# FFN tail in split float32r behind a run-time test of the weights' low bits, with the exact float32 tail as the other branch

A Trainium2 kernel in Tile, reviewed for correctness before it was run.

## The reference

~~~python
import numpy as np
import jax
import jax.numpy as jnp
def _softmax(x, axis=-1):
    return jax.nn.softmax(x, axis=axis)
def _gelu(x):
    return jax.nn.gelu(x, approximate=True)
def _silu(x):
    return jax.nn.silu(x)
def _sigmoid(x):
    return jax.nn.sigmoid(x)
def _layernorm(x, axis=-1, eps=1e-05):
    m = jnp.mean(x, axis=axis, keepdims=True)
    v = jnp.var(x, axis=axis, keepdims=True)
    return (x - m) / jnp.sqrt(v + eps)
def _scatter_add(tgt, idx, src, axis=0):
    return tgt.at[idx].add(src)
def _segment_sum(src, seg, n):
    return jax.ops.segment_sum(src, seg, n)
kernel_name = 'mk_gnn_ffn_d1_gnn_r8_61fc6c'
def setup_inputs(seed: int=0):
    np.random.seed(seed)
    _w = jnp.asarray
    def _rec_inputs():
        import jax
        import jax.numpy as jnp
        _gk = jax.random.key(seed)
        x = -0.0005963 + 1.001 * jax.random.normal(jax.random.fold_in(_gk, 1), (384, 1024), jnp.float32)
        src = jax.random.randint(jax.random.fold_in(_gk, 2), (12288,), 0, 384, jnp.int32)
        dst = jnp.minimum((384 * jax.random.uniform(jax.random.fold_in(_gk, 3), (12288,)) ** 2.0).astype(jnp.int32), 3071)
        _o = jnp.argsort(dst, stable=True)
        src = src[_o]
        dst = dst[_o]
        edge_type_5 = jax.random.randint(jax.random.fold_in(_gk, 12), (12288,), 0, 5, jnp.int32)
        return (x, src, dst, edge_type_5)
    x, src, dst, edge_type_5 = _rec_inputs()
    def _L0_gnn_setup():
        import jax, jax.numpy as jnp
        import numpy as np
        N = 384
        E = 12288
        IN_F = 1024
        OUT_F = 1024
        H = 16
        D = OUT_F // H
        NUM_ETYPES = 4
        def _build_mask(edge_index, edge_type, edge_type_weights, dtype):
            src, dst = (edge_index[0], edge_index[1])
            w = jax.nn.softplus(edge_type_weights)
            mask = jnp.full((N, N), -jnp.inf, dtype=dtype)
            mask = mask.at[src, dst].set(w[edge_type - 1])
            diag = jnp.diagonal(mask)
            idx = jnp.arange(N)
            mask = mask.at[idx, idx].set(jnp.where(jnp.isneginf(diag), w[3], diag))
            return mask
        key = jax.random.key(seed)
        ks = jax.random.split(key, 20)
        p = lambda k, shape: jax.random.normal(k, shape, dtype=jnp.float32) * 0.02
        return {'x': jax.random.normal(ks[0], (N, IN_F), dtype=jnp.float32), 'edge_index': jax.random.randint(ks[1], (2, E), 0, N), 'edge_type': jax.random.randint(ks[2], (E,), 1, NUM_ETYPES + 1), 'edge_type_weights': jnp.ones((NUM_ETYPES,), jnp.float32) + 0.1 * jax.random.normal(ks[3], (NUM_ETYPES,), dtype=jnp.float32), 'wq': p(ks[4], (OUT_F, IN_F)), 'bq': p(ks[5], (OUT_F,)), 'wk': p(ks[6], (OUT_F, IN_F)), 'bk': p(ks[7], (OUT_F,)), 'wv': p(ks[8], (OUT_F, IN_F)), 'bv': p(ks[9], (OUT_F,)), 'wiq': p(ks[10], (OUT_F, OUT_F)), 'biq': p(ks[11], (OUT_F,)), 'wik': p(ks[12], (OUT_F, OUT_F)), 'bik': p(ks[13], (OUT_F,)), 'wiv': p(ks[14], (OUT_F, OUT_F)), 'biv': p(ks[15], (OUT_F,)), 'wo': p(ks[16], (OUT_F, OUT_F)), 'bo': p(ks[17], (OUT_F,))}
    _L0_gnn_all = _L0_gnn_setup()
    _L0_gnn_in = {k: v for k, v in _L0_gnn_all.items() if k in ('edge_type_weights', 'wq', 'bq', 'wk', 'bk', 'wv', 'bv', 'wiq', 'biq', 'wik', 'bik', 'wiv', 'biv', 'wo', 'bo')}
    del _L0_gnn_all
    def _L0_ffn_setup():
        import jax, jax.numpy as jnp
        import numpy as np
        D_IN, D_HID = (1024, 512)
        def _ternary(key, shape):
            return jax.random.randint(key, shape, -1, 2).astype(jnp.float32)
        def _tlin(x, w, s):
            return jnp.einsum('bsi,oi->bso', x, w) * s
        key = jax.random.key(seed)
        ks = jax.random.split(key, 12)
        inv = lambda fan: 1.0 / np.sqrt(fan).astype(np.float32)
        return {'x': jax.random.normal(ks[0], (4, 256, D_IN), dtype=jnp.float32), 'w1_w': _ternary(ks[1], (D_HID, D_IN)), 'w1_s': jax.random.uniform(ks[2], (D_HID,), dtype=jnp.float32) * inv(D_IN), 'w2_w': _ternary(ks[3], (D_HID, D_IN)), 'w2_s': jax.random.uniform(ks[4], (D_HID,), dtype=jnp.float32) * inv(D_IN), 'h1_w': _ternary(ks[5], (D_HID, D_HID)), 'h1_s': jax.random.uniform(ks[6], (D_HID,), dtype=jnp.float32) * inv(D_HID), 'h2_w': _ternary(ks[7], (D_HID, D_HID)), 'h2_s': jax.random.uniform(ks[8], (D_HID,), dtype=jnp.float32) * inv(D_HID), 'w3_w': _ternary(ks[9], (D_IN, D_HID)), 'w3_s': jax.random.uniform(ks[10], (D_IN,), dtype=jnp.float32) * inv(D_HID)}
    _L0_ffn_all = _L0_ffn_setup()
    _L0_ffn_in = {k: v for k, v in _L0_ffn_all.items() if k in ('w1_w', 'w1_s', 'w2_w', 'w2_s', 'h1_w', 'h1_s', 'h2_w', 'h2_s', 'w3_w', 'w3_s')}
    del _L0_ffn_all
    return {'x': x, 'src': src, 'dst': dst, 'edge_type_5': edge_type_5, 'L0_gnn_edge_type_weights': _L0_gnn_in['edge_type_weights'], 'L0_gnn_wq': _L0_gnn_in['wq'], 'L0_gnn_bq': _L0_gnn_in['bq'], 'L0_gnn_wk': _L0_gnn_in['wk'], 'L0_gnn_bk': _L0_gnn_in['bk'], 'L0_gnn_wv': _L0_gnn_in['wv'], 'L0_gnn_bv': _L0_gnn_in['bv'], 'L0_gnn_wiq': _L0_gnn_in['wiq'], 'L0_gnn_biq': _L0_gnn_in['biq'], 'L0_gnn_wik': _L0_gnn_in['wik'], 'L0_gnn_bik': _L0_gnn_in['bik'], 'L0_gnn_wiv': _L0_gnn_in['wiv'], 'L0_gnn_biv': _L0_gnn_in['biv'], 'L0_gnn_wo': _L0_gnn_in['wo'], 'L0_gnn_bo': _L0_gnn_in['bo'], 'L0_ffn_w1_w': _L0_ffn_in['w1_w'], 'L0_ffn_w1_s': _L0_ffn_in['w1_s'], 'L0_ffn_w2_w': _L0_ffn_in['w2_w'], 'L0_ffn_w2_s': _L0_ffn_in['w2_s'], 'L0_ffn_h1_w': _L0_ffn_in['h1_w'], 'L0_ffn_h1_s': _L0_ffn_in['h1_s'], 'L0_ffn_h2_w': _L0_ffn_in['h2_w'], 'L0_ffn_h2_s': _L0_ffn_in['h2_s'], 'L0_ffn_w3_w': _L0_ffn_in['w3_w'], 'L0_ffn_w3_s': _L0_ffn_in['w3_s']}
def reference(x, src, dst, edge_type_5, L0_gnn_edge_type_weights, L0_gnn_wq, L0_gnn_bq, L0_gnn_wk, L0_gnn_bk, L0_gnn_wv, L0_gnn_bv, L0_gnn_wiq, L0_gnn_biq, L0_gnn_wik, L0_gnn_bik, L0_gnn_wiv, L0_gnn_biv, L0_gnn_wo, L0_gnn_bo, L0_ffn_w1_w, L0_ffn_w1_s, L0_ffn_w2_w, L0_ffn_w2_s, L0_ffn_h1_w, L0_ffn_h1_s, L0_ffn_h2_w, L0_ffn_h2_s, L0_ffn_w3_w, L0_ffn_w3_s):
    import jax
    import jax.numpy as jnp
    def _L0_gnn_ref(x, edge_index, edge_type, edge_type_weights, wq, bq, wk, bk, wv, bv, wiq, biq, wik, bik, wiv, biv, wo, bo):
        import jax, jax.numpy as jnp
        import numpy as np
        N = 384
        E = 12288
        IN_F = 1024
        OUT_F = 1024
        H = 16
        D = OUT_F // H
        NUM_ETYPES = 4
        def _build_mask(edge_index, edge_type, edge_type_weights, dtype):
            src, dst = (edge_index[0], edge_index[1])
            w = jax.nn.softplus(edge_type_weights)
            mask = jnp.full((N, N), -jnp.inf, dtype=dtype)
            mask = mask.at[src, dst].set(w[edge_type - 1])
            diag = jnp.diagonal(mask)
            idx = jnp.arange(N)
            mask = mask.at[idx, idx].set(jnp.where(jnp.isneginf(diag), w[3], diag))
            return mask
        q = x @ wq.T + bq
        k = x @ wk.T + bk
        v = x @ wv.T + bv
        q2 = (q @ wiq.T + biq).reshape(N, H, D).transpose(1, 0, 2)
        k2 = (k @ wik.T + bik).reshape(N, H, D).transpose(1, 0, 2)
        v2 = (v @ wiv.T + biv).reshape(N, H, D).transpose(1, 0, 2)
        mask = _build_mask(edge_index, edge_type, edge_type_weights, x.dtype)
        scale = 1.0 / np.sqrt(D).astype(np.float32)
        scores = jnp.einsum('hnd,hmd->hnm', q2, k2) * scale + mask[None]
        attn = jax.nn.softmax(scores, axis=-1)
        out = jnp.einsum('hnm,hmd->hnd', attn, v2)
        out = out.transpose(1, 0, 2).reshape(N, OUT_F)
        return out @ wo.T + bo
    def _L0_ffn_ref(x, w1_w, w1_s, w2_w, w2_s, h1_w, h1_s, h2_w, h2_s, w3_w, w3_s):
        import jax, jax.numpy as jnp
        import numpy as np
        D_IN, D_HID = (1024, 512)
        def _ternary(key, shape):
            return jax.random.randint(key, shape, -1, 2).astype(jnp.float32)
        def _tlin(x, w, s):
            return jnp.einsum('bsi,oi->bso', x, w) * s
        h = jax.nn.silu(_tlin(x, w1_w, w1_s)) * _tlin(x, w2_w, w2_s)
        h = jax.nn.gelu(_tlin(h, h1_w, h1_s), approximate=False)
        h = jax.nn.gelu(_tlin(h, h2_w, h2_s), approximate=False)
        return _tlin(h, w3_w, w3_s)
    edge_index = jnp.stack([src, dst])
    x = x + _L0_gnn_ref(_layernorm(x, axis=-1), edge_index, edge_type_5, L0_gnn_edge_type_weights, L0_gnn_wq, L0_gnn_bq, L0_gnn_wk, L0_gnn_bk, L0_gnn_wv, L0_gnn_bv, L0_gnn_wiq, L0_gnn_biq, L0_gnn_wik, L0_gnn_bik, L0_gnn_wiv, L0_gnn_biv, L0_gnn_wo, L0_gnn_bo)
    x = x + _L0_ffn_ref(_layernorm(x, axis=-1)[None], L0_ffn_w1_w, L0_ffn_w1_s, L0_ffn_w2_w, L0_ffn_w2_s, L0_ffn_h1_w, L0_ffn_h1_s, L0_ffn_h2_w, L0_ffn_h2_s, L0_ffn_w3_w, L0_ffn_w3_s)[0]
    return x
_drawn_inputs = setup_inputs
def setup_inputs(seed=0):
    import zlib
    import numpy as np
    out = dict(_drawn_inputs(seed))
    spreads = {}
    factors = {}
    for name, (base, spread) in spreads.items():
        noise = np.random.default_rng([zlib.crc32(name.encode()), seed]).standard_normal(out[name].shape)
        drawn = base * np.exp(spread * noise) if base else spread * noise
        out[name] = jnp.asarray(drawn.astype(out[name].dtype))
    for name, factor in factors.items():
        out[name] = (out[name] * factor).astype(out[name].dtype)
    return out
~~~

## The kernel before

This version passed the check below.

~~~python
from contextlib import ExitStack
import concourse.bass as bass
import concourse.tile as tile
from concourse import mybir
from concourse.masks import make_identity
from concourse._compat import with_exitstack
FP = mybir.dt.float32
BF = mybir.dt.bfloat16
HF = mybir.dt.float16
I32 = mybir.dt.int32
AF = mybir.ActivationFunctionType
ALU = mybir.AluOpType
N = 384
F = 1024
FH = 512
E = 12288
H = 16
D = 64
P = 128
NT = N // P
KF = F // P
KH = FH // P
NCOL = E // P
DEEP = 2
CHUNK = 8
CELLS = N * N
EPS = 1e-5
FAR = 1e30
BQ, BK, BV, BIQ, BIK, W1S, W2S, H1S, H2S = 0, 8, 16, 24, 32, 40, 44, 48, 52
NVEC = 56
@with_exitstack
def gnn_ffn_kernel(ctx: ExitStack, tc: tile.TileContext, x, edges, etw, vecs, rows,
                   wq, wiq, wk, wik, wv, wiv, wo, w1, w2, h1, h2, w3, out):
    nc = tc.nc
    const = ctx.enter_context(tc.tile_pool(name="const", bufs=1))
    wpool = ctx.enter_context(tc.tile_pool(name="weights", bufs=4))
    act = ctx.enter_context(tc.tile_pool(name="act", bufs=1))
    stage = ctx.enter_context(tc.tile_pool(name="stage", bufs=2))
    small = ctx.enter_context(tc.tile_pool(name="small", bufs=4))
    ps_mm = ctx.enter_context(tc.tile_pool(name="ps_mm", bufs=3, space=bass.MemoryType.PSUM))
    engines = mybir.EngineType
    order = ctx.enter_context(ExitStack())
    order.enter_context(tc.manual_schedule(
        engines={engines.SP, engines.Activation, engines.DVE, engines.PE}))
    wt = const.tile([P, 4], FP, name="wt")
    nc.scalar.dma_start(wt, bass.AP(tensor=etw.tensor, offset=etw.offset, ap=[[0, P], [1, 4]]))
    ed = const.tile([P, 3, NCOL], I32, name="ed")
    nc.scalar.dma_start(ed, edges)
    xs = act.tile([P, NT, F], FP, name="xs")
    for t in range(NT):
        nc.sync.dma_start(xs[:, t, :], x[t * P:(t + 1) * P, :])
    vec = const.tile([P, NVEC], FP, name="vec")
    nc.scalar.dma_start(vec, vecs)
    row = const.tile([P, 3, F], FP, name="row")
    def load_rows():
        nc.sync.dma_start(row, bass.AP(tensor=rows.tensor, offset=rows.offset,
                                       ap=[[0, P], [F, 3], [1, F]]))
    def load_w(name, parts):
        w = wpool.tile([P, 8 * FH], FP, tag="w", name=name)
        views, at = [], 0
        for src, c0, c1 in parts:
            k, n = src.shape[0] // P, c1 - c0
            v = w[:, at:at + k * n].rearrange("p (k n) -> p k n", k=k)
            tc.keep_in_program_order(
                nc.sync.dma_start(v, src[:, c0:c1].rearrange("(k p) n -> p k n", p=P)))
            views.append(v)
            at += k * n
        return views
    ident = const.tile([P, P], FP, name="ident")
    make_identity(nc, ident)
    eps = const.tile([P, 1], FP, name="eps")
    nc.vector.memset(eps, EPS)
    negw = const.tile([P, 4], FP, name="negw")
    biqs = const.tile([P, KF], FP, name="biqs")
    nmask = const.tile([P, NT, N], FP, name="nmask")
    def moments(t):
        st = small.tile([P, 2, 6], FP, name="st")
        for i in range(2):
            nc.vector.bn_stats(st[:, i, :], xs[:, t, i * FH:(i + 1) * FH])
        mv = small.tile([P, 2], FP, name="mv")
        nc.vector.bn_aggr(mv, st.rearrange("p a b -> p (a b)"))
        sd = small.tile([P, 1], FP, name="sd")
        nc.scalar.activation(sd, mv[:, 1:2], AF.Sqrt, bias=eps, scale=1.0)
        rs = small.tile([P, 1], FP, name="rs")
        nc.vector.reciprocal(rs, sd)
        mr = small.tile([P, 1], FP, name="mr")
        nc.vector.scalar_tensor_tensor(mr, mv[:, 0:1], -1.0, rs, op0=ALU.mult, op1=ALU.mult)
        return mv, rs, mr
    def layernorm_T(t):
        mv, rs, mr = moments(t)
        xn = stage.tile([P, F], FP, tag="stage", name="xn")
        nc.vector.tensor_scalar(xn[:, :FH], xs[:, t, :FH], mv[:, 0:1], rs,
                                op0=ALU.subtract, op1=ALU.mult)
        nc.scalar.activation(xn[:, FH:], xs[:, t, FH:], AF.Identity, bias=mr, scale=rs)
        return xn
    def transpose_in(xn, t, dst):
        for g in range(2):
            pt = ps_mm.tile([P, 4, P], FP, tag="mm", name="pt")
            for i in range(4):
                k = 4 * g + i
                nc.tensor.transpose(pt[:, i, :], xn[:, k * P:(k + 1) * P], ident)
            nc.scalar.copy(dst[:, 4 * g:4 * g + 4, t * P:(t + 1) * P], pt)
    def matmul_T(w, src, o):
        nk = w.shape[1]
        ps = ps_mm.tile([P, 512], FP, tag="mm", name="ps")
        for k in range(nk):
            nc.tensor.matmul(ps[:, :N], lhsT=w[:, k, o * P:(o + 1) * P], rhs=src[:, k, :],
                             start=(k == 0), stop=(k == nk - 1))
        return ps[:, :N]
    def matmul_R(w, src, t):
        nk = w.shape[1]
        ps = ps_mm.tile([P, 512], FP, tag="mm", name="ps")
        for k in range(nk):
            nc.tensor.matmul(ps[:, :w.shape[2]], lhsT=src[:, k, t * P:(t + 1) * P], rhs=w[:, k, :],
                             start=(k == 0), stop=(k == nk - 1))
        return ps[:, :w.shape[2]]
    halves = lambda name, w: [(f"{name}{i}", [(w, i * FH, (i + 1) * FH)]) for i in range(2)]
    plan = (halves("wq", wq) + halves("wiq", wiq) + halves("wv", wv) + halves("wiv", wiv)
            + halves("wk", wk) + halves("wik", wik) + halves("wo", wo)
            + [("w1", [(w1, 0, FH)]), ("w2", [(w2, 0, FH)]),
               ("h12", [(h1, 0, FH), (h2, 0, FH)]), ("w3", [(w3, 0, F)])])
    queue = []
    def prefetch():
        if plan:
            queue.append(load_w(*plan.pop(0)))
    prefetch()
    q2T = act.tile([P, KF, N], FP, name="q2T")
    k2T = act.tile([P, KF, N], FP, name="k2T")
    v2 = act.tile([P, NT, F], FP, name="v2")
    xT = act.tile([P, KF, N], FP, tag="xT", name="xT")
    with tc.tile_pool(name="edge", bufs=1) as ep, tc.tile_pool(name="krow", bufs=2) as krp, \
            tc.tile_pool(name="table", bufs=1, space=bass.MemoryType.DRAM) as dram:
        tab = dram.tile([CELLS + DEEP * P, 1], FP, name="tab")
        keyd = dram.tile([NCOL, P], FP, name="keyd")
        nc.gpsimd.memset(nmask, 0.0)
        for t in range(NT):
            nc.gpsimd.affine_select(nmask[:, t, :], nmask[:, t, :], pattern=[[1, N]], base=-t * P,
                                    channel_multiplier=-1, compare_op=ALU.not_equal, fill=1.0)
        jp = ep.tile([P, DEEP * P], I32, name="jp")
        nc.gpsimd.iota(jp, pattern=[[1, DEEP * P]], base=0, channel_multiplier=-1)
        spare = ep.tile([P, CHUNK], FP, name="spare")
        nc.gpsimd.iota(spare, pattern=[[0, CHUNK // DEEP], [P, DEEP]], base=CELLS,
                       channel_multiplier=1, allow_small_or_imprecise_dtypes=True)
        sp = ep.tile([P, 4, 4], FP, name="sp")
        nc.vector.scalar_tensor_tensor(sp[:, 0, :], wt, -1.0, wt, op0=ALU.mult, op1=ALU.max)
        nc.scalar.activation(sp[:, 1, :], sp[:, 0, :], AF.Exp, scale=-1.0)
        nc.scalar.activation(sp[:, 2, :], sp[:, 1, :], AF.Ln, bias=1.0, scale=1.0)
        later = ep.tile([P, DEEP * P], FP, name="later")
        nc.vector.tensor_scalar(later, jp, 0.0, None, op0=ALU.is_gt)
        bare = ep.tile([P, NT, N], FP, name="bare")
        nc.vector.tensor_scalar(bare, nmask, 0.0, FAR, op0=ALU.is_equal, op1=ALU.mult)
        edf = ep.tile([P, 2, NCOL], FP, name="edf")
        nc.vector.tensor_copy(edf, ed[:, 0:2, :])
        key = ep.tile([P, NCOL], FP, name="key")
        nc.vector.scalar_tensor_tensor(key, edf[:, 0, :], float(N), edf[:, 1, :],
                                       op0=ALU.mult, op1=ALU.add)
        kt = ps_mm.tile([P, 512], FP, tag="mm", name="kt")
        nc.tensor.transpose(kt[:NCOL, :P], key, ident)
        xn = [layernorm_T(0)]
        keyr = ep.tile([NCOL, P], FP, name="keyr")
        nc.vector.tensor_copy(keyr, kt[:NCOL, :P])
        nc.sync.dma_start(keyd, keyr)
        for t in range(NT):
            if t + 1 < NT:
                xn.append(layernorm_T(t + 1))
            transpose_in(xn[t], t, xT)
        nc.vector.scalar_tensor_tensor(sp[:, 3, :], wt, 0.0, sp[:, 2, :], op0=ALU.max, op1=ALU.add)
        nc.vector.tensor_scalar(negw, sp[:, 3, :], -1.0, None, op0=ALU.mult)
        nc.vector.scalar_tensor_tensor(bare, nmask, negw[:, 3:4], bare, op0=ALU.mult, op1=ALU.add)
        cells = tab[:CELLS, 0].rearrange("(t p m) -> p t m", t=NT, p=P)
        cnt = ep.tile([P, NCOL], FP, name="cnt")
        cell = ep.tile([P, NCOL], I32, name="cell")
        val = ep.tile([P, NCOL], FP, name="val")
        def values():
            ty = ep.tile([P, NCOL], I32, name="ty")
            nc.vector.tensor_scalar(ty, ed[:, 2, :], 3.0, None, op0=ALU.add)
            ty3 = ep.tile([P, NCOL], I32, name="ty3")
            nc.vector.tensor_single_scalar(ty3, ty, 3, op=ALU.bitwise_and)
            for j in range(4):
                vj = ep.tile([P, NCOL], FP, tag="vj", name="vj")
                nc.vector.tensor_scalar(vj if j else val, ty3, float(j), negw[:, j:j + 1],
                                        op0=ALU.is_equal, op1=ALU.mult)
                if j:
                    nc.vector.tensor_add(val, val, vj)
        def keys(c0):
            n = min(CHUNK + DEEP - 1, NCOL - c0)
            kr = krp.tile([P, CHUNK + DEEP - 1, P], FP, tag="kr", name="kr")
            src = keyd[c0:c0 + n, :]
            nc.sync.dma_start(kr[:, :n, :], bass.AP(tensor=src.tensor, offset=src.offset,
                                                    ap=[[0, P], [P, n], [1, P]]))
            return kr.rearrange("p c j -> p (c j)")
        def targets(c0, krf):
            for j in range(CHUNK):
                c = c0 + j
                w = min(DEEP, NCOL - c) * P
                jk = krp.tile([P, DEEP * P], BF, tag="jk", name="jk")
                nc.vector.scalar_tensor_tensor(jk[:, :w], krf[:, j * P:j * P + w], key[:, c:c + 1],
                                               later[:, :w], op0=ALU.is_equal, op1=ALU.mult,
                                               accum_out=cnt[:, c:c + 1])
            s = slice(c0, c0 + CHUNK)
            lost = krp.tile([P, CHUNK], FP, tag="lost", name="lost")
            nc.vector.scalar_tensor_tensor(lost, cnt[:, s], 0.0, spare, op0=ALU.is_gt, op1=ALU.mult)
            nc.vector.tensor_tensor(cell[:, s], key[:, s], lost, op=ALU.max)
        sent = []
        def after(ins, earlier):
            tc.add_manual_dep(ins, earlier.name, mybir.DependencyInfo(
                mybir.DependencyClass.Sync, mybir.DependencyReason.DATA), reason="table")
        def scatter(c0):
            for c in range(c0, c0 + CHUNK):
                i = nc.gpsimd.indirect_dma_start(
                    out=tab, in_=val[:, c:c + 1], in_offset=None,
                    out_offset=bass.IndirectOffsetOnAxis(ap=cell[:, c:c + 1], axis=0)).ins
                for other in sent[-DEEP + 1:]:
                    tc.declare_no_dep(i, other, reason="no cell in common")
                if len(sent) >= DEEP:
                    after(i, sent[-DEEP])
                sent.append(i)
        nc.vector.tensor_scalar(biqs, vec[:, BIQ:BIQ + KF], -0.125, None, op0=ALU.mult)
        for c0 in range(0, NCOL, CHUNK):
            kr = keys(c0)
            if c0 == 0:
                nc.sync.dma_start(cells, bare)
                prefetch()
            targets(c0, kr)
            if c0 == 0:
                values()
            scatter(c0)
            if c0 in (2 * CHUNK, 5 * CHUNK):
                prefetch()
        load_rows()
        read = nc.gpsimd.dma_start(nmask, cells).ins
        for i in sent[-DEEP:]:
            after(read, i)
        def project(src, name, bias, dst=None, scale=1.0):
            if dst is None:
                dst = act.tile([P, KF, N], FP, tag="t", name=name, bufs=2)
            for half in range(2):
                (w,) = queue.pop(0)
                for i in range(4):
                    o = 4 * half + i
                    ps = matmul_T(w, src, i)
                    nc.scalar.activation(dst[:, o, :], ps, AF.Identity, bias=bias[:, o:o + 1],
                                         scale=scale)
                prefetch()
            return dst
        qT = project(xT, "qT", vec[:, BQ:])
        project(qT, "q2T", biqs, dst=q2T, scale=-0.125)
        vT = project(xT, "vT", vec[:, BV:])
        for half in range(2):
            (w,) = queue.pop(0)
            c = slice(half * FH, (half + 1) * FH)
            for t in range(NT):
                ps = matmul_R(w, vT, t)
                nc.vector.tensor_add(v2[:, t, c], ps, row[:, 0, c])
            prefetch()
        for t in range(NT):
            tc.keep_in_program_order(
                nc.gpsimd.tensor_add(xs[:, t, :], xs[:, t, :], row[:, 1, :]))
        kT = project(xT, "kT", vec[:, BK:])
    wik = [queue.pop(0)[0] for _ in range(2)]
    aT = act.tile([P, KF, N], FP, tag="xT", name="aT")
    with tc.tile_pool(name="attn", bufs=1) as ap, \
            tc.tile_pool(name="ps_sc", bufs=2, space=bass.MemoryType.PSUM) as ps_sc, \
            tc.tile_pool(name="ps_pt", bufs=3, space=bass.MemoryType.PSUM) as ps_pt:
        pTs = [act.tile([P, KF, N], FP, tag="t", name="pTa", bufs=2),
               ap.tile([P, 2 * NT, N], FP, name="pTb")]
        es, dens = {}, {}
        def project_k2():
            for o in range(KF):
                ps = ps_mm.tile([P, 512], FP, tag="mm", name="ps")
                for k in range(KF):
                    nc.tensor.matmul(ps[:, :N], lhsT=wik[o // 4][:, k, o % 4 * P:(o % 4 + 1) * P],
                                     rhs=kT[:, k, :], start=(k == 0), stop=(k == KF - 1))
                    if k == KF - 1:
                        nc.scalar.activation(k2T[:, o, :], ps[:, :N], AF.Identity,
                                             bias=vec[:, BIK + o:BIK + o + 1])
                        if o % 4 == 3:
                            prefetch()
                    yield
        def scores(u):
            pair, t = divmod(u, NT)
            out = []
            for j in range(2):
                sc = ps_sc.tile([P, 512], FP, tag="sc", name="sc")
                r = slice(j * D, (j + 1) * D)
                nc.tensor.matmul(sc[:, :N], lhsT=q2T[r, pair, t * P:(t + 1) * P],
                                 rhs=k2T[r, pair, :], start=True, stop=True)
                out.append(sc)
            return out
        def exponentials(u, scs):
            t = u % NT
            es[u] = []
            dens[u] = small.tile([P, 2], FP, name="den")
            for j, sc in enumerate(scs):
                s = ap.tile([P, N], FP, tag="s", name="s", bufs=3)
                lo = small.tile([P, 1], FP, name="lo")
                nc.vector.tensor_tensor_reduce(s, sc[:, :N], nmask[:, t, :], 1.0, 3e38,
                                               op0=ALU.add, op1=ALU.min, accum_out=lo)
                e = ap.tile([P, N], FP, tag="e", name="e", bufs=6)
                nc.scalar.activation(e, s, AF.Exp, bias=lo, scale=-1.0,
                                     accum_out=dens[u][:, j:j + 1])
                es[u].append(e)
        def normalised(u):
            rd = small.tile([P, 2], FP, name="rd")
            nc.vector.reciprocal(rd, dens.pop(u))
            for j, e in enumerate(es[u]):
                nc.vector.tensor_scalar(e, e, rd[:, j:j + 1], None, op0=ALU.mult)
        def transposed(u):
            pair, t = divmod(u, NT)
            out = []
            for j, e in enumerate(es.pop(u)):
                pt = ps_pt.tile([P, NT, P], FP, tag="pt", name="pp")
                for m in range(NT):
                    nc.tensor.transpose(pt[:, m, :], e[:, m * P:(m + 1) * P], ident)
                out.append((pTs[pair % 2][:, j * NT:(j + 1) * NT, t * P:(t + 1) * P], pt))
            return out
        def weighted(pair):
            av = ps_mm.tile([P, 512], FP, tag="mm", name="av")
            for m in range(NT):
                for j in range(2):
                    h = 2 * pair + j
                    nc.tensor.matmul(av[j * D:(j + 1) * D, :N], lhsT=v2[:, m, h * D:(h + 1) * D],
                                     rhs=pTs[pair % 2][:, j * NT + m, :],
                                     start=(m == 0), stop=(m == NT - 1))
            nc.scalar.copy(aT[:, pair, :], av[:, :N])
        units = H // 2 * NT
        k2 = project_k2()
        done = 0
        for _ in range(2 * KF):
            next(k2)
        for u in range(units + 3):
            scs = scores(u) if u < units else None
            pt = transposed(u - 2) if 2 <= u < units + 2 else None
            if pt:
                nc.scalar.copy(*pt[0])
            if 1 <= u <= units:
                normalised(u - 1)
            if scs:
                exponentials(u, scs)
            if pt:
                nc.vector.tensor_copy(*pt[1])
            if u >= 3 and (u - 3) % NT == NT - 1:
                weighted((u - 3) // NT)
            share = min((u + 1) * 6 * KF // (units - 4), 6 * KF)
            for _ in range(share - done):
                next(k2)
            done = share
        for _ in k2:
            pass
    order.close()
    for half in range(2):
        (w,) = queue.pop(0)
        c = slice(half * FH, (half + 1) * FH)
        for t in range(NT):
            ps = matmul_R(w, aT, t)
            nc.vector.tensor_add(xs[:, t, c], ps, xs[:, t, c])
        prefetch()
    x2T = act.tile([P, KF, N], FP, tag="xT", name="x2T")
    for t in range(NT):
        transpose_in(layernorm_T(t), t, x2T)
    (w1s,), (w2s,) = queue.pop(0), queue.pop(0)
    g1 = act.tile([P, KF, N], FP, tag="t", name="g1", bufs=2)
    for o in range(KH):
        p1 = matmul_T(w1s, x2T, o)
        sl = stage.tile([P, N], FP, tag="sl", name="sl")
        nc.scalar.activation(sl, p1, AF.Silu, scale=vec[:, W1S + o:W1S + o + 1])
        p2 = matmul_T(w2s, x2T, o)
        nc.vector.scalar_tensor_tensor(g1[:, o, :], p2, vec[:, W2S + o:W2S + o + 1], sl,
                                       op0=ALU.mult, op1=ALU.mult)
    for w, s in zip(queue.pop(0), (H1S, H2S)):
        g2 = act.tile([P, KF, N], FP, tag="t", name="g2", bufs=2)
        for o in range(KH):
            ps = matmul_T(w, g1, o)
            nc.scalar.activation(g2[:, o, :], ps, AF.Gelu, scale=vec[:, s + o:s + o + 1])
        g1 = g2
    (w3s,) = queue.pop(0)
    parts = [(t, c, FH) for t in range(NT) for c in range(0, F, FH)]
    t, c, n = parts.pop()
    for t, c, n in parts + [(t, c, n // 2), (t, c + n // 2, n // 2)]:
        ps = matmul_R(w3s[:, :, c:c + n], g1, t)
        y = stage.tile([P, FH], FP, tag="stage", name="y")
        nc.vector.tensor_mul(y[:, :n], ps, row[:, 2, c:c + n])
        nc.vector.tensor_add(y[:, :n], y[:, :n], xs[:, t, c:c + n])
        nc.sync.dma_start(out[t * P:(t + 1) * P, c:c + n], y[:, :n])
def kernel(**inputs):
    import numpy as np
    import concourse.bacc as bacc
    from concourse.bass_utils import run_bass_kernel_spmd
    a = {k: np.asarray(v) for k, v in inputs.items()}
    g = lambda n: a["L0_gnn_" + n]
    f = lambda n: a["L0_ffn_" + n]
    T = lambda w: np.ascontiguousarray(w.T)
    col = lambda v: v.reshape(-1, P).T
    ins = {
        "x": np.ascontiguousarray(a["x"]),
        "edges": np.ascontiguousarray(np.stack(
            [a[n].reshape(NCOL, P).T for n in ("src", "dst", "edge_type_5")], axis=1)),
        "etw": np.ascontiguousarray(g("edge_type_weights")),
        "vecs": np.ascontiguousarray(np.concatenate(
            [col(g(n)) for n in ("bq", "bk", "bv", "biq", "bik")]
            + [col(f(n)) for n in ("w1_s", "w2_s", "h1_s", "h2_s")], axis=1)),
        "rows": np.ascontiguousarray(np.stack([g("biv"), g("bo"), f("w3_s")])),
        **{n: T(g(n)) for n in ("wq", "wiq", "wk", "wik", "wv", "wiv", "wo")},
        **{n: T(f(n + "_w")) for n in ("w1", "w2", "h1", "h2", "w3")},
    }
    nc = bacc.Bacc("TRN2", target_bir_lowering=False, num_devices=1)
    args = [nc.dram_tensor(f"in_{n}", v.shape, mybir.dt.from_np(v.dtype), kind="ExternalInput").ap()
            for n, v in ins.items()]
    out = nc.dram_tensor("out", (N, F), FP, kind="ExternalOutput").ap()
    with tile.TileContext(nc) as tc:
        gnn_ffn_kernel(tc, *args, out)
    r = run_bass_kernel_spmd(nc, [{f"in_{n}": v for n, v in ins.items()}], core_ids=[0])
    return r.results[0]["out"]
~~~

## The change

The five FFN weight matrices are ternary, so float32r holds them exactly, and float32r matmuls cost less than float32 ones. The kernel ORs the raw bits of all FFN weights during the attention projections, reduces their low twelve bits to one flag, and branches on it. The fast branch loads the weights as float32r through GpSimd. It splits each activation into a rounded part and a remainder and accumulates both products in one PSUM group; the other branch keeps the plain float32 tail. The output projection and second layernorm move ahead of the branch, and w1 and w2 are loaded early for the fast case.

~~~diff
--- before.py
+++ after.py
@@ -4,8 +4,9 @@
 from concourse import mybir
 from concourse.masks import make_identity
 from concourse._compat import with_exitstack
 FP = mybir.dt.float32
+FR = mybir.dt.float32r
 BF = mybir.dt.bfloat16
 HF = mybir.dt.float16
 I32 = mybir.dt.int32
 AF = mybir.ActivationFunctionType
@@ -54,23 +55,26 @@
     row = const.tile([P, 3, F], FP, name="row")
     def load_rows():
         nc.sync.dma_start(row, bass.AP(tensor=rows.tensor, offset=rows.offset,
                                        ap=[[0, P], [F, 3], [1, F]]))
-    def load_w(name, parts):
-        w = wpool.tile([P, 8 * FH], FP, tag="w", name=name)
+    def load_w(name, parts, rounded=False):
+        w = wpool.tile([P, 8 * FH], FR if rounded else FP, tag="w", name=name)
         views, at = [], 0
         for src, c0, c1 in parts:
             k, n = src.shape[0] // P, c1 - c0
             v = w[:, at:at + k * n].rearrange("p (k n) -> p k n", k=k)
+            queue = nc.gpsimd if rounded else nc.sync
             tc.keep_in_program_order(
-                nc.sync.dma_start(v, src[:, c0:c1].rearrange("(k p) n -> p k n", p=P)))
+                queue.dma_start(v, src[:, c0:c1].rearrange("(k p) n -> p k n", p=P)))
             views.append(v)
             at += k * n
         return views
     ident = const.tile([P, P], FP, name="ident")
     make_identity(nc, ident)
     eps = const.tile([P, 1], FP, name="eps")
     nc.vector.memset(eps, EPS)
+    ones = const.tile([P, 1], FP, name="ones")
+    nc.vector.memset(ones, 1.0)
     negw = const.tile([P, 4], FP, name="negw")
     biqs = const.tile([P, KF], FP, name="biqs")
     nmask = const.tile([P, NT, N], FP, name="nmask")
     def moments(t):
@@ -85,14 +89,16 @@
         nc.vector.reciprocal(rs, sd)
         mr = small.tile([P, 1], FP, name="mr")
         nc.vector.scalar_tensor_tensor(mr, mv[:, 0:1], -1.0, rs, op0=ALU.mult, op1=ALU.mult)
         return mv, rs, mr
-    def layernorm_T(t):
+    def layernorm(t, xn):
         mv, rs, mr = moments(t)
-        xn = stage.tile([P, F], FP, tag="stage", name="xn")
         nc.vector.tensor_scalar(xn[:, :FH], xs[:, t, :FH], mv[:, 0:1], rs,
                                 op0=ALU.subtract, op1=ALU.mult)
         nc.scalar.activation(xn[:, FH:], xs[:, t, FH:], AF.Identity, bias=mr, scale=rs)
+    def layernorm_T(t):
+        xn = stage.tile([P, F], FP, tag="stage", name="xn")
+        layernorm(t, xn)
         return xn
     def transpose_in(xn, t, dst):
         for g in range(2):
             pt = ps_mm.tile([P, 4, P], FP, tag="mm", name="pt")
@@ -115,11 +121,12 @@
                              start=(k == 0), stop=(k == nk - 1))
         return ps[:, :w.shape[2]]
     halves = lambda name, w: [(f"{name}{i}", [(w, i * FH, (i + 1) * FH)]) for i in range(2)]
     plan = (halves("wq", wq) + halves("wiq", wiq) + halves("wv", wv) + halves("wiv", wiv)
-            + halves("wk", wk) + halves("wik", wik) + halves("wo", wo)
-            + [("w1", [(w1, 0, FH)]), ("w2", [(w2, 0, FH)]),
-               ("h12", [(h1, 0, FH), (h2, 0, FH)]), ("w3", [(w3, 0, F)])])
+            + halves("wk", wk) + halves("wik", wik) + halves("wo", wo))
+    ffn = [("w1", [(w1, 0, FH)]), ("w2", [(w2, 0, FH)]),
+           ("h12", [(h1, 0, FH), (h2, 0, FH)]), ("w3", [(w3, 0, F)])]
+    early = []
     queue = []
     def prefetch():
         if plan:
             queue.append(load_w(*plan.pop(0)))
@@ -230,8 +237,21 @@
         load_rows()
         read = nc.gpsimd.dma_start(nmask, cells).ins
         for i in sent[-DEEP:]:
             after(read, i)
+        bits = ep.tile([P, FH], I32, name="bits")
+        nc.vector.memset(bits, 0)
+        pieces = [(w, i) for w in (w1, w2, h1, h2, w3)
+                  for i in range(w.shape[0] * w.shape[1] // (P * F))]
+        def inspect(n):
+            for _ in range(min(n, len(pieces))):
+                w, i = pieces.pop(0)
+                raw = stage.tile([P, F], FP, tag="stage", name="raw")
+                nc.sync.dma_start(raw, bass.AP(tensor=w.tensor, offset=w.offset + i * P * F,
+                                               ap=[[F, P], [1, F]]))
+                for h in range(2):
+                    nc.vector.tensor_tensor(bits, bits, raw[:, h * FH:(h + 1) * FH].bitcast(I32),
+                                            op=ALU.bitwise_or)
         def project(src, name, bias, dst=None, scale=1.0):
             if dst is None:
                 dst = act.tile([P, KF, N], FP, tag="t", name=name, bufs=2)
             for half in range(2):
@@ -243,10 +263,13 @@
                                          scale=scale)
                 prefetch()
             return dst
         qT = project(xT, "qT", vec[:, BQ:])
+        inspect(4)
         project(qT, "q2T", biqs, dst=q2T, scale=-0.125)
+        inspect(6)
         vT = project(xT, "vT", vec[:, BV:])
+        inspect(6)
         for half in range(2):
             (w,) = queue.pop(0)
             c = slice(half * FH, (half + 1) * FH)
             for t in range(NT):
@@ -256,8 +279,20 @@
         for t in range(NT):
             tc.keep_in_program_order(
                 nc.gpsimd.tensor_add(xs[:, t, :], xs[:, t, :], row[:, 1, :]))
         kT = project(xT, "kT", vec[:, BK:])
+        n = FH
+        while n > 1:
+            n //= 2
+            nc.vector.tensor_tensor(bits[:, :n], bits[:, :n], bits[:, n:2 * n], op=ALU.bitwise_or)
+        nc.vector.tensor_single_scalar(bits[:, 0:1], bits[:, 0:1], 0xFFF, op=ALU.bitwise_and)
+        bitf = ep.tile([P, 1], FP, name="bitf")
+        nc.vector.tensor_copy(bitf, bits[:, 0:1])
+        fl = ps_mm.tile([P, 512], FP, tag="mm", name="fl")
+        nc.tensor.matmul(fl[:1, :1], lhsT=bitf, rhs=ones, start=True, stop=True)
+        flag = const.tile([1, 1], I32, name="flag")
+        nc.vector.tensor_copy(flag, fl[:1, :1])
+        low_bits = nc.values_load(flag[0:1, 0:1], min_val=0, max_val=P * 0xFFF)
     wik = [queue.pop(0)[0] for _ in range(2)]
     aT = act.tile([P, KF, N], FP, tag="xT", name="aT")
     with tc.tile_pool(name="attn", bufs=1) as ap, \
             tc.tile_pool(name="ps_sc", bufs=2, space=bass.MemoryType.PSUM) as ps_sc, \
@@ -274,9 +309,9 @@
                     if k == KF - 1:
                         nc.scalar.activation(k2T[:, o, :], ps[:, :N], AF.Identity,
                                              bias=vec[:, BIK + o:BIK + o + 1])
                         if o % 4 == 3:
-                            prefetch()
+                            early.append(load_w(*ffn[o // 4], rounded=True))
                     yield
         def scores(u):
             pair, t = divmod(u, NT)
             out = []
@@ -346,43 +381,101 @@
                 next(k2)
             done = share
         for _ in k2:
             pass
+    wos = [queue.pop(0)[0] for _ in range(2)]
+    xn = act.tile([P, NT, F], FP, tag="v2", name="xn")
+    for t in range(NT):
+        for half in range(2):
+            c = slice(half * FH, (half + 1) * FH)
+            ps = matmul_R(wos[half], aT, t)
+            nc.vector.tensor_add(xs[:, t, c], ps, xs[:, t, c])
+        layernorm(t, xn[:, t, :])
+    def rest(fast):
+        act_dt = FR if fast else FP
+        n_parts = 2 if fast else 1
+        def operand(kf, name, tag, **kw):
+            a = act.tile([P, n_parts * kf, N], act_dt, tag=tag, name=name, **kw)
+            return [a[:, i * kf:(i + 1) * kf, :] for i in range(n_parts)]
+        def operands(kf, name, tags):
+            return [act.tile([P, kf, N], act_dt, tag=tags[i], name=name) for i in range(n_parts)]
+        def remainder(lo, full, hi):
+            nc.vector.tensor_tensor(lo, full, hi.bitcast(FP), op=ALU.subtract)
+        def order_of(nk):
+            return ([(i, k) for i in range(n_parts) for k in range(nk - 1)]
+                    + [(i, nk - 1) for i in range(n_parts)])
+        def mm_T(w, src, o):
+            ps = ps_mm.tile([P, 512], FP, tag="mm", name="ps")
+            todo = order_of(w.shape[1])
+            for i, k in todo:
+                nc.tensor.matmul(ps[:, :N], lhsT=w[:, k, o * P:(o + 1) * P], rhs=src[i][:, k, :],
+                                 start=(i, k) == todo[0], stop=(i, k) == todo[-1])
+            return ps[:, :N]
+        def mm_R(w, src, t):
+            n = w.shape[2]
+            ps = ps_mm.tile([P, 512], FP, tag="mm", name="ps")
+            todo = order_of(w.shape[1])
+            for i, k in todo:
+                nc.tensor.matmul(ps[:, :n], lhsT=src[i][:, k, t * P:(t + 1) * P], rhs=w[:, k, :],
+                                 start=(i, k) == todo[0], stop=(i, k) == todo[-1])
+            return ps[:, :n]
+        def transpose_x2(t):
+            for g in range(2):
+                pt = ps_mm.tile([P, 4, P], FP, tag="mm", name="pt")
+                for i in range(4):
+                    k = 4 * g + i
+                    nc.tensor.transpose(pt[:, i, :], xn[:, t, k * P:(k + 1) * P], ident)
+                to = [x[:, 4 * g:4 * g + 4, t * P:(t + 1) * P] for x in x2T]
+                nc.scalar.copy(to[0], pt)
+                if fast:
+                    remainder(to[1], pt, to[0])
+        x2T = operands(KF, "x2T", ("q2T", "k2T"))
+        if not fast:
+            plan.extend(ffn)
+            for _ in ffn:
+                prefetch()
+        for t in range(NT):
+            transpose_x2(t)
+        if fast:
+            (w1s,), (w2s,) = early
+            h12, (w3s,) = [load_w(*p, rounded=True) for p in ffn[2:]]
+        else:
+            (w1s,), (w2s,), h12, (w3s,) = [queue.pop(0) for _ in ffn]
+        g = operand(KH, "g1", "t", bufs=2)
+        for o in range(KH):
+            p1 = mm_T(w1s, x2T, o)
+            sl = stage.tile([P, N], FP, tag="sl", name="sl")
+            nc.scalar.activation(sl, p1, AF.Silu, scale=vec[:, W1S + o:W1S + o + 1])
+            p2 = mm_T(w2s, x2T, o)
+            full = stage.tile([P, N], FP, tag="gf", name="gf") if fast else g[0][:, o, :]
+            nc.vector.scalar_tensor_tensor(full, p2, vec[:, W2S + o:W2S + o + 1], sl,
+                                           op0=ALU.mult, op1=ALU.mult)
+            if fast:
+                nc.scalar.copy(g[0][:, o, :], full)
+                remainder(g[1][:, o, :], full, g[0][:, o, :])
+        for i, (w, s) in enumerate(zip(h12, (H1S, H2S))):
+            g2 = operand(KH, "g2", "t", bufs=2)
+            for o in range(KH):
+                ps = mm_T(w, g, o)
+                full = stage.tile([P, N], FP, tag="gf", name="gf") if fast else g2[0][:, o, :]
+                nc.scalar.activation(full, ps, AF.Gelu, scale=vec[:, s + o:s + o + 1])
+                if fast:
+                    nc.vector.tensor_copy(g2[0][:, o, :], full)
+                    remainder(g2[1][:, o, :], full, g2[0][:, o, :])
+            g = g2
+        parts = [(t, c, FH) for t in range(NT) for c in range(0, F, FH)]
+        t, c, n = parts.pop()
+        for t, c, n in parts + [(t, c, n // 2), (t, c + n // 2, n // 2)]:
+            ps = mm_R(w3s[:, :, c:c + n], g, t)
+            y = stage.tile([P, FH], FP, tag="stage", name="y")
+            nc.vector.tensor_mul(y[:, :n], ps, row[:, 2, c:c + n])
+            nc.vector.tensor_add(y[:, :n], y[:, :n], xs[:, t, c:c + n])
+            nc.sync.dma_start(out[t * P:(t + 1) * P, c:c + n], y[:, :n])
+    with tc.If(low_bits == 0, preferred_fallthrough_block=True) as exact:
+        rest(True)
+    with exact.Else():
+        rest(False)
     order.close()
-    for half in range(2):
-        (w,) = queue.pop(0)
-        c = slice(half * FH, (half + 1) * FH)
-        for t in range(NT):
-            ps = matmul_R(w, aT, t)
-            nc.vector.tensor_add(xs[:, t, c], ps, xs[:, t, c])
-        prefetch()
-    x2T = act.tile([P, KF, N], FP, tag="xT", name="x2T")
-    for t in range(NT):
-        transpose_in(layernorm_T(t), t, x2T)
-    (w1s,), (w2s,) = queue.pop(0), queue.pop(0)
-    g1 = act.tile([P, KF, N], FP, tag="t", name="g1", bufs=2)
-    for o in range(KH):
-        p1 = matmul_T(w1s, x2T, o)
-        sl = stage.tile([P, N], FP, tag="sl", name="sl")
-        nc.scalar.activation(sl, p1, AF.Silu, scale=vec[:, W1S + o:W1S + o + 1])
-        p2 = matmul_T(w2s, x2T, o)
-        nc.vector.scalar_tensor_tensor(g1[:, o, :], p2, vec[:, W2S + o:W2S + o + 1], sl,
-                                       op0=ALU.mult, op1=ALU.mult)
-    for w, s in zip(queue.pop(0), (H1S, H2S)):
-        g2 = act.tile([P, KF, N], FP, tag="t", name="g2", bufs=2)
-        for o in range(KH):
-            ps = matmul_T(w, g1, o)
-            nc.scalar.activation(g2[:, o, :], ps, AF.Gelu, scale=vec[:, s + o:s + o + 1])
-        g1 = g2
-    (w3s,) = queue.pop(0)
-    parts = [(t, c, FH) for t in range(NT) for c in range(0, F, FH)]
-    t, c, n = parts.pop()
-    for t, c, n in parts + [(t, c, n // 2), (t, c + n // 2, n // 2)]:
-        ps = matmul_R(w3s[:, :, c:c + n], g1, t)
-        y = stage.tile([P, FH], FP, tag="stage", name="y")
-        nc.vector.tensor_mul(y[:, :n], ps, row[:, 2, c:c + n])
-        nc.vector.tensor_add(y[:, :n], y[:, :n], xs[:, t, c:c + n])
-        nc.sync.dma_start(out[t * P:(t + 1) * P, c:c + n], y[:, :n])
 def kernel(**inputs):
     import numpy as np
     import concourse.bacc as bacc
     from concourse.bass_utils import run_bass_kernel_spmd
~~~

## The check

The check is the build for the chip, then a run in the instruction-level simulator with its race detector on. The run must end, and the outputs must be finite and agree with the reference within bounds. The ways it can end:

A. it passes
B. a data race: two accesses to the same memory (SBUF, PSUM or DRAM) that nothing orders, a PSUM bank conflict among them
C. a semaphore race: a wait that different increments can meet, or an increment or clear that is not ordered with a wait and can change what the wait sees
D. deadlock or hang: instructions wait on each other for ever, whether the build finds the cycle, the simulator stops, or the run times out
E. NaN or inf turns up in an output or on the way
F. wrong values: finite, but they differ from the reference by more than the check allows
G. a read of memory that was never written or still holds another tile's data, or an access out of bounds
H. the build refuses the kernel: no space, an operand or instruction that the hardware rules do not allow, or a check of the builder such as low-precision accumulation
I. the chip stops the program with an error

## The review, before the run

**Weight slots (tag `w`, 4 bufs).** `plan` now holds 14 loads: 1 at the start, 3 among the edge chunks, then 2 in each of qT, q2T, vT, v2 and kT. The pops are 10 there, 2 for `wik` and 2 for `wos`, so both lists end empty.
- During `project_k2`, w1 waits for wik0's slot while wik1, wo0 and wo1 stay live. w2 then takes wik1's slot.
- In the fast branch, h12 and w3 take the two wo slots, giving four live.
- The Else branch loads all four again. In the worst case the early pair stays held through the whole If/Else and only two slots are free. Then w1 and w2 fill them, h12 waits for w1's last matmul and w3 for w2's. Only the SP queue waits, and neither the transposes nor g1 need SP before then. There is no cycle.

**Other reused tags.** `xn` in `v2` follows the last `weighted` matmul. `x2T` in `q2T`/`k2T` follows the last scores. g1/g2 in `t` (2 bufs) need two at once. All these slots are 12288 bytes per partition.

**SBUF space.** Per partition: const about 19.0 KB, weights 65.5, act 86.0, stage 14.3 with the new `gf`, small 1.2. The edge phase adds about 23.1 KB including `bits`; attention adds 23.0. The peak is near 209.1 KB, against about 212,800 bytes usable. It fits with a few KB spare. PSUM stays at 3+2+3 banks; `fl` uses `ps_mm`.

**Bit test.** The pieces number 4+4+2+2+4 = 16, and `inspect` consumes 4+6+6. Each piece is a contiguous run of `P * F` words. `bits` is zeroed first, and the halving OR uses disjoint ranges. ±1.0 and 0 have zero low twelve bits, so the flag is 0 and the fast branch runs. The `fl` matmul writes the one element that is read. `max_val=P * 0xFFF` is 524160, exact in fp32.

**Flag and deadlock.** DVE writes `flag` and the engines load it. SP, ACT, DVE and PE keep program order. Everything before the flag on DVE depends on earlier loads and results, not on later GpSimd work. The raw loads rotate over two `stage` slots, freed by DVE ORs that come earlier in program order.

**float32r rules.** The cast load is issued by `nc.gpsimd`; the Trainium skill's "DMA: Bandwidth & Descriptors" says a float32r destination always casts and that casting needs the software path. The other operands come from ACT copies, DVE copies or DVE subtracts with float32r output. Both operands of every fast matmul are FR, with output at partition 0 and N of 384, 512 or 256.

**PSUM sharing.** `remainder(to[1], pt, to[0])` reads the bank that ACT reads, but needs ACT's result in `to[0]`, so the two reads are ordered. It has one PSUM input, within the limit in the skill's "PSUM — Partial Sum Buffer".

**Accumulation.** `order_of` visits every (part, k) once. `start` is only on `todo[0]` and `stop` only on `todo[-1]`. All columns of x2T and all hi and lo rows of g1/g2 are written before use.

**Numerics.** `hi.bitcast(FP)` subtracts the value actually stored. With twelve-bit parts the leftover is about 2^-24 relative, and the ternary weights are exact. A slightly narrower rounding would still be harmless.

**Least trusted place.** `with tc.If(low_bits == 0, preferred_fallthrough_block=True)` inside the manual schedule. DMAs for w1 and w2 are issued before the branch and consumed in one arm only. Both arms write `out` and share tags. Waits and counts across the arms rest on the framework; no kernel line contradicts it.

Chances: A 0.74, B 0.04, C 0.03, D 0.06, E 0.01, F 0.03, G 0.02, H 0.06, I 0.01.

Forecast: A

## The result

The version passed the check.

## An earlier try

An earlier version of this change deadlocked:

~~~text
DeadlockException: Deadlock detected!
Tile h12_2305 (needed by I-2306, InstDMACopy from kernel.py::67) is waiting for a slot of tag 'w' of pool 'weights' (bufs=4); all of that tag's slots are held by w1_1538, w2_1989, wo0_1222, wo1_1264.
If the tiles on a line above must be live at the same time, raise bufs= for their tag or give some of them another tag.
  line 504, in kernel: with tile.TileContext(nc) as tc:
~~~

From that version to this one:

~~~diff
--- before.py
+++ after.py
@@ -90,12 +90,14 @@
         mr = small.tile([P, 1], FP, name="mr")
         nc.vector.scalar_tensor_tensor(mr, mv[:, 0:1], -1.0, rs, op0=ALU.mult, op1=ALU.mult)
         return mv, rs, mr
-    def layernorm_T(t):
+    def layernorm(t, xn):
         mv, rs, mr = moments(t)
-        xn = stage.tile([P, F], FP, tag="stage", name="xn")
         nc.vector.tensor_scalar(xn[:, :FH], xs[:, t, :FH], mv[:, 0:1], rs,
                                 op0=ALU.subtract, op1=ALU.mult)
         nc.scalar.activation(xn[:, FH:], xs[:, t, FH:], AF.Identity, bias=mr, scale=rs)
+    def layernorm_T(t):
+        xn = stage.tile([P, F], FP, tag="stage", name="xn")
+        layernorm(t, xn)
         return xn
     def transpose_in(xn, t, dst):
         for g in range(2):
@@ -381,6 +383,13 @@
         for _ in k2:
             pass
     wos = [queue.pop(0)[0] for _ in range(2)]
+    xn = act.tile([P, NT, F], FP, tag="v2", name="xn")
+    for t in range(NT):
+        for half in range(2):
+            c = slice(half * FH, (half + 1) * FH)
+            ps = matmul_R(wos[half], aT, t)
+            nc.vector.tensor_add(xs[:, t, c], ps, xs[:, t, c])
+        layernorm(t, xn[:, t, :])
     def rest(fast):
         act_dt = FR if fast else FP
         n_parts = 2 if fast else 1
@@ -409,33 +418,23 @@
                 nc.tensor.matmul(ps[:, :n], lhsT=src[i][:, k, t * P:(t + 1) * P], rhs=w[:, k, :],
                                  start=(i, k) == todo[0], stop=(i, k) == todo[-1])
             return ps[:, :n]
-        def project_out(t):
-            for half in range(2):
-                c = slice(half * FH, (half + 1) * FH)
-                ps = matmul_R(wos[half], aT, t)
-                nc.vector.tensor_add(xs[:, t, c], ps, xs[:, t, c])
-        def transpose_x2(xn, t):
+        def transpose_x2(t):
             for g in range(2):
                 pt = ps_mm.tile([P, 4, P], FP, tag="mm", name="pt")
                 for i in range(4):
                     k = 4 * g + i
-                    nc.tensor.transpose(pt[:, i, :], xn[:, k * P:(k + 1) * P], ident)
+                    nc.tensor.transpose(pt[:, i, :], xn[:, t, k * P:(k + 1) * P], ident)
                 to = [x[:, 4 * g:4 * g + 4, t * P:(t + 1) * P] for x in x2T]
                 nc.scalar.copy(to[0], pt)
                 if fast:
                     remainder(to[1], pt, to[0])
         x2T = operands(KF, "x2T", ("q2T", "k2T"))
-        xn = []
-        for t in range(NT):
-            project_out(t)
-            xn.append(layernorm_T(t))
-            if t:
-                transpose_x2(xn[t - 1], t - 1)
         if not fast:
             plan.extend(ffn)
-            for _ in range(len(ffn)):
+            for _ in ffn:
                 prefetch()
-        transpose_x2(xn[-1], NT - 1)
+        for t in range(NT):
+            transpose_x2(t)
         if fast:
             (w1s,), (w2s,) = early
             h12, (w3s,) = [load_w(*p, rounded=True) for p in ffn[2:]]
~~~

## Which parts matter

Each of these was run through the same check:

- the change without its part at lines 278 to 384 (from `prefetch()`) of the kernel before: was refused by the build ("IndexError: pop from empty list /   line 446, in kernel: gnn_ffn_kernel(tc, *args, out) /   line 396, in gnn_ffn_kernel: (w1s,), (w2s,) = queue.pop(0), queue.pop(0)")

## Why

**Weight slots decide this change.** Tag `w` has four slots. When kT is done, wik0, wik1, wo0 and wo1 hold them. `early.append(load_w(*ffn[o // 4], rounded=True))` then loads w1 after the last read of wik0 (o = 3), and w2 after the last read of wik1 (o = 7). At that point w1, w2, wo0 and wo1 are live.

The earlier try shows how close this is. In code order, the holders wo0 and wo1 are loaded first, by the two `prefetch()` calls of kT, and w1 and w2 follow in `project_k2`. The waiter h12 comes later, in `rest(True)`. `project_out` was then inside `rest`, so the Else arm, later still, read wo0 and wo1 again. A tile's release waits for all its accessors, so h12 waited for readers placed after it.

w1 and w2 are also listed as holders, although their only readers are in the g1 loop of the same arm, which does not need h12. This suggests that a tile loaded outside the `If` is not given back in the middle of an arm. That is an inference; no run isolates it.

In this version `ps = matmul_R(wos[half], aT, t)` stands before the `If`, so wo0 and wo1 are free when the arms start. h12 and w3 take those two slots in the fast arm. In the Else arm two slots are enough even if the early pair stays held. w1 and w2 fill them, h12 follows the arm's own w1, and w3 follows its w2.

**The normalised rows.** Both arms transpose all three row tiles. `xn = act.tile([P, NT, F], FP, tag="v2", name="xn")` keeps them in one tile, in the slot that v2 leaves. Rotating them before the branch through tag `stage`, with two slots, would leave the third tile waiting for readers inside the arms. Not run.

**The load counts.** `plan` holds 14 entries and the code up to `wos` pops 14. The run with one part left out supports this: the old tail's line that pops w1 and w2, by the count the fifteenth and sixteenth, failed with "IndexError: pop from empty list". The FFN loads must therefore come from `early`, from `load_w` or from `plan.extend(ffn)`, as the new tail does.

**The accumulation group.** `order_of` lists every (part, k) once, and only `todo[0]` carries start. Had each part started at its own k = 0, the second start would have cleared the written-bits, as the Trainium skill's "PSUM — Partial Sum Buffer" states for the first matmul of a group. That matmul would itself overwrite the high part's sums gathered so far, and they would be lost. Not run.

**The split.** `nc.vector.tensor_tensor(lo, full, hi.bitcast(FP), op=ALU.subtract)` subtracts what was actually stored, whatever the rounding was. In `transpose_x2`, where `full` is the PSUM tile, it also needs ACT's `hi`, so DVE reads that bank only after ACT's copy.

**The flag.** The 16 pieces are consumed as 4 + 6 + 6. The OR works on raw bits, and ±1.0 and 0 have zero low bits. The sum over partitions has no negative terms, so it is zero only when every partition's bits are zero.

**Not settled.** By the code these inputs take the fast arm, so the Else arm was built but its values were not checked. The width of float32r is not stated in anything shown; the 0xFFF test assumes it. The fix also moved the Else arm's loads in front of all three transposes and changed the storage of `xn`, and no run separates those from the move of the output projection.

## On a chip

The simulated inputs lead to the fast arm, so the Else arm's values, its waits at run time and its DMA counts stay open, as does whether the chip rounds to float32r as simulated. This rests on the code and the ternary inputs; nothing shown gives the width of float32r.

## The review in hindsight

The forecast was right. The deciding step was the slot count: "In the fast branch, h12 and w3 take the two wo slots", followed by a worst case in which "the early pair stays held through the whole If/Else and only two slots are free". The earlier try's message lists w1 and w2 among the holders at h12's load, which fits that worst case. The left-out-part run agrees with the count of 14 loads and 14 pops.

Two gaps remain. The review did not name what frees the wo slots, namely that `matmul_R(wos[half], aT, t)` stands before the `If`; of the differences from the deadlocked version, that position is the one that bears on these slots. It said that the fast branch runs, but did not draw the consequence that the check says nothing of the Else arm's values. Its "twelve-bit parts" has no support in anything shown beyond the mask in the code.

## What to carry to other kernels

When a branch with two arms is added, list the tiles loaded before it that either arm reads, and take their slots away before counting what the arms may load. Move work that both arms would repeat, and that reads such tiles, in front of the branch, as the output projection was here. When a list of prefetches is split, count entries against pops again through every consumer. Note which arm the test inputs take, because the other is built but its values are not checked.
